# A change to a kernel

A Trainium2 kernel in Tile. Each change is traced through the code before it is run; then its result is given, and at the end why.

## The kernel

This version passes the check below.

~~~python
from collections import deque, namedtuple
from contextlib import ExitStack
import concourse.bass as bass
import concourse.tile as tile
from concourse import mybir
from concourse.bass import ts
from concourse.masks import make_identity
from concourse._compat import with_exitstack
FP = mybir.dt.float32
BF = mybir.dt.bfloat16
I32 = mybir.dt.int32
AF = mybir.ActivationFunctionType
ALU = mybir.AluOpType
AX = mybir.AxisListType
PSUM = bass.MemoryType.PSUM
P = 128
QB = 512
SUPPRESS = 20.0
EPS = 1e-5
Piece = namedtuple("Piece", "run cost")
def spans(total, step):
    return [(a, min(step, total - a)) for a in range(0, total, step)]
@with_exitstack
def tile_cross_attention_stack(ctx: ExitStack, tc: tile.TileContext, t: dict, out: bass.AP):
    nc = tc.nc
    x, cond = t["x"], t["ctx_2048"]
    _, S, C = x.shape
    _, T, CT = cond.shape
    NQ = S // P
    NC = C // P
    NCT = CT // P
    NB = S // QB
    QT = QB // P
    TCH = spans(T, P)
    NT = len(TCH)
    TBK = spans(T, 512)
    NK = len(TBK)
    TAIL, NTAIL = TBK[-1]
    masked_names = ["L0_xattn_", "L2_xattn_", "L3_xattn_"]
    NP = 21
    const = ctx.enter_context(tc.tile_pool(name="const", bufs=1))
    weights = ctx.enter_context(tc.tile_pool(name="weights", bufs=2))
    heads = ctx.enter_context(tc.tile_pool(name="heads", bufs=2))
    probs = ctx.enter_context(tc.tile_pool(name="probs", bufs=NP))
    work = ctx.enter_context(tc.tile_pool(name="work", bufs=2))
    small = ctx.enter_context(tc.tile_pool(name="small", bufs=2))
    dram = ctx.enter_context(tc.tile_pool(name="dram", bufs=1, space=bass.MemoryType.DRAM))
    ps_s = ctx.enter_context(tc.tile_pool(name="ps_s", bufs=1, space=PSUM))
    ps_o = ctx.enter_context(tc.tile_pool(name="ps_o", bufs=1, space=PSUM))
    ps_m = ctx.enter_context(tc.tile_pool(name="ps_m", bufs=1, space=PSUM))
    ident = const.tile([P, P], FP, name="ident")
    make_identity(nc, ident)
    ones = const.tile([P, P], FP, name="ones")
    nc.vector.memset(ones, 1.0)
    banks = ps_s.tile([P, 6, QB], FP, name="s")
    class Banks:
        used = list(range(6))
        def take(self, found):
            for i in found:
                self.used.remove(i)
                self.used.append(i)
        def pair(self, of=(0, 2)):
            i = min(of, key=lambda i: max(self.used.index(i), self.used.index(i + 1)))
            self.take((i, i + 1))
            return banks[:, i : i + 2, :]
        def one(self, of):
            i = next(i for i in self.used if i < of)
            self.take((i,))
            return banks[:, i, :]
    psum = Banks()
    xs = const.tile([P, NB, NC, QB], FP, name="xs")
    x_rows = [probs.tile([P, QT, C], FP, name="p") for _ in range(NB)]
    for b in range(NB):
        nc.scalar.dma_start(
            out=x_rows[b], in_=x[0, ts(b, QB), :].rearrange("(n p) c -> p n c", p=P)
        )
    xT_dram = [dram.tile([NB, P, NC, QB], FP, name=f"xT{l}") for l in range(4)]
    ctxT_dram = dram.tile([P, NCT, T], FP, name="ctxT")
    NL = len(masked_names)
    NTOK = 4 * NL
    def token_numbers():
        idx = const.tile([P, NTOK], I32, name="tok_idx")
        for l, name in enumerate(masked_names):
            for s, which in ((0, "A"), (2, "B")):
                nc.sync.dma_start(
                    out=idx[:, 4 * l + s : 4 * l + s + 2],
                    in_=t[name + "token_indices_" + which]
                    .rearrange("(o s) -> o s", o=1).to_broadcast((P, 2)),
                )
        tok = const.tile([P, NTOK], FP, name="tok")
        nc.vector.tensor_copy(tok, idx)
        wrap = small.tile([P, NTOK], FP, name="wrap", bufs=1)
        nc.vector.tensor_scalar(wrap, tok, 0.0, float(T), ALU.is_lt, ALU.mult)
        nc.vector.tensor_tensor(tok, tok, wrap, ALU.add)
        return tok
    def key_order(tok):
        N = NT + NTAIL
        pos = probs.tile([P, N], FP, name="p")
        nc.gpsimd.iota(
            pos[:, :NT], pattern=[[P, NT]], base=0, channel_multiplier=1,
            allow_small_or_imprecise_dtypes=True,
        )
        nc.gpsimd.iota(
            pos[:, NT:], pattern=[[1, NTAIL]], base=TAIL, channel_multiplier=0,
            allow_small_or_imprecise_dtypes=True,
        )
        square = [P, NTOK, NTOK]
        def across(v):
            return v.rearrange("p (j o) -> p j o", o=1).to_broadcast(square)
        def along(v):
            return v.rearrange("p (o i) -> p o i", o=1).to_broadcast(square)
        before = probs.tile(square, FP, name="p")
        nc.gpsimd.memset(before, 1.0)
        nc.gpsimd.affine_select(
            before, before, pattern=[[1, NTOK], [-1, NTOK]], compare_op=ALU.is_gt, fill=0.0,
            base=0, channel_multiplier=0,
        )
        pair = probs.tile(square, FP, name="p")
        first = const.tile([P, NTOK], FP, name="first")
        keep = small.tile([P, NTOK], FP, name="keep", bufs=1)
        nc.vector.tensor_tensor(pair, across(tok), along(tok), ALU.is_equal)
        nc.vector.tensor_tensor(pair, pair, before, ALU.mult)
        nc.vector.tensor_reduce(first, pair, AX.X, ALU.max)
        nc.vector.tensor_scalar(first, first, 0.0, None, ALU.is_equal)
        nc.vector.scalar_tensor_tensor(first, tok, 0.0, first, ALU.is_ge, ALU.mult)
        nc.vector.scalar_tensor_tensor(first, tok, float(T), first, ALU.is_lt, ALU.mult)
        rank = const.tile([P, NTOK], FP, name="rank")
        nc.vector.tensor_tensor(pair, along(tok), across(tok), ALU.is_lt)
        nc.vector.tensor_tensor(pair, pair, along(first), ALU.mult)
        nc.vector.tensor_reduce(rank, pair, AX.X, ALU.add)
        count = small.tile([P, 1], FP, name="count", bufs=1)
        nc.vector.tensor_reduce(count, first, AX.X, ALU.add)
        where = small.tile([P, NTOK], FP, name="where", bufs=1)
        nc.vector.tensor_tensor(where, tok, rank, ALU.subtract)
        nc.vector.tensor_tensor(where, where, first, ALU.mult)
        nc.vector.tensor_scalar(keep, first, -4.0 * T, 4.0 * T, ALU.mult, ALU.add)
        nc.vector.tensor_tensor(where, where, keep, ALU.add)
        mine = small.tile([P, NTOK], FP, name="mine", bufs=1)
        nc.vector.tensor_tensor(mine, tok, first, ALU.mult)
        wide = [P, N, NTOK]
        def tokens_of(v):
            return v.rearrange("p (o j) -> p o j", o=1).to_broadcast(wide)
        def at_positions(v):
            return v.rearrange("p (n o) -> p n o", o=1).to_broadcast(wide)
        test = probs.tile(wide, FP, name="p")
        src = const.tile([P, N], FP, name="src")
        spec = probs.tile([P, N], FP, name="p")
        place = probs.tile([P, N], FP, name="p")
        nc.vector.tensor_tensor(test, at_positions(pos), tokens_of(where), ALU.is_ge)
        nc.vector.tensor_reduce(src, test, AX.X, ALU.add)
        nc.vector.tensor_tensor(src, src, pos, ALU.add)
        nc.vector.tensor_scalar(place, pos, count, float(T), ALU.add, ALU.subtract)
        nc.vector.scalar_tensor_tensor(src, place, 0.0, src, ALU.is_lt, ALU.mult)
        nc.vector.tensor_tensor(test, at_positions(place), tokens_of(rank), ALU.is_equal)
        nc.vector.tensor_tensor(test, test, tokens_of(mine), ALU.mult)
        nc.vector.tensor_reduce(spec, test, AX.X, ALU.add)
        nc.vector.tensor_tensor(src, src, spec, ALU.add)
        rows = const.tile([P, NT], I32, name="src_rows")
        nc.vector.tensor_copy(rows, src[:, :NT])
        return rows, src[:, NT:]
    def context_slice(c, held):
        a = TCH[c][0]
        n = sum(m for _, m in TCH[c : c + 2])
        ct = work.tile([P, NCT, 2 * P], FP, name="ct", bufs=3)
        nc.sync.dma_start(out=ct[:, :, :n], in_=ctxT_dram[:, :, a : a + n])
        for d in range(len(TCH[c : c + 2])):
            held[c + d] = lambda k, d=d: ct[:, k, d * P : (d + 1) * P]
    def first_context_slice(i):
        tiles = [probs.tile([P, 2, 512], FP, name="p") for _ in range(NCT // 2)]
        a0, n0 = TBK[i]
        for c in range(4 * i, min(4 * i + 4, NT)):
            a, n = TCH[c]
            rows = probs.tile([P, CT], FP, name="p")
            nc.gpsimd.indirect_dma_start(
                out=rows[:n, :], out_offset=None, in_=cond[0],
                in_offset=bass.IndirectOffsetOnAxis(ap=src_rows[:n, c : c + 1], axis=0),
            )
            pt = psum.pair().rearrange("p h (k n) -> p (h k) n", n=P)
            for k in range(NCT):
                nc.tensor.transpose(pt[:, k, :n], rows[:n, ts(k, P)], ident[:n, :n])
            for k, ct in zip(range(0, NCT, 2), tiles):
                to = ct[:, :, a - a0 : a - a0 + n]
                if k:
                    nc.vector.tensor_copy(to, pt[:, k : k + 2, :n])
                else:
                    nc.scalar.copy(to, pt[:, k : k + 2, :n])
        for k, ct in zip(range(0, NCT, 2), tiles):
            nc.sync.dma_start(out=ctxT_dram[:, k : k + 2, a0 : a0 + n0], in_=ct[:, :, :n0])
        return lambda c, k: tiles[k // 2][:, k % 2, TCH[c][0] - a0 : TCH[c][0] - a0 + P]
    RA, RB, RE = 0, 3, 6
    HALVES = (0, 64)
    tail_keys = [const.tile([P, NTAIL], BF, name=f"tail_keys{l}") for l in range(NL)]
    bias_rows = const.tile([P, S], BF, name="bias_rows")
    def three_parts(src, shape, put):
        rest = src
        for i in range(2):
            part = small.tile([P, *shape], BF, name=f"part{i}")
            nc.vector.tensor_copy(part, rest)
            nc.vector.tensor_copy(put(i), part)
            less = small.tile([P, *shape], FP, name=f"less{i}")
            nc.vector.tensor_tensor(less, rest, part, ALU.subtract)
            rest = less
        nc.vector.tensor_copy(put(2), rest)
    def token_rows():
        masks = probs.tile([P, 2, NQ], FP, name="p")
        with nc.allow_non_contiguous_dma(reason="2048 values of a mask, once"):
            nc.sync.dma_start(out=masks[:, 0, :], in_=t["mask_S_fk1"].rearrange("(n p) -> p n", p=P))
            nc.sync.dma_start(out=masks[:, 1, :], in_=t["mask_S_fk0"].rearrange("(n p) -> p n", p=P))
        nc.vector.tensor_scalar(masks, masks, -1.0, 1.0, ALU.mult, ALU.add)
        nc.vector.tensor_scalar(masks, masks, -SUPPRESS, None, ALU.mult)
        bias_cols = probs.tile([P, QT, P], FP, name="p")
        nc.gpsimd.memset(bias_cols, 0.0)
        parts = probs.tile([P, 6, NQ], FP, name="p")
        for m in range(2):
            three_parts(masks[:, m, :], [NQ], lambda i: parts[:, 3 * m + i, :])
        row_of = small.tile([P, 2], FP, name="row_of", bufs=1)
        for j, (r0, r1) in enumerate(((RA, RB), (RB, RE))):
            for h in HALVES:
                nc.vector.tensor_reduce(
                    row_of[h : h + 64, j : j + 1], ident[h : h + 64, h + r0 : h + r1], AX.X, ALU.add
                )
        for b in range(NB):
            for h in HALVES:
                nc.vector.tensor_copy(
                    bias_cols[:, :, h + RA : h + RE],
                    parts[:, :, b * QT : (b + 1) * QT].rearrange("p r q -> p q r"),
                )
            pt = ps_m.tile([P, QT, P], FP, name="pm")
            for q in range(QT):
                nc.tensor.transpose(pt[:, q, :], bias_cols[:, q, :], ident)
            nc.vector.tensor_copy(bias_rows[:, ts(b, QB)], pt.rearrange("p a b -> p (a b)"))
        for l in range(NL):
            marks = probs.tile([P, 2, NTAIL], FP, name="p")
            for to, j in ((0, 0), (1, 2)):
                nc.vector.tensor_scalar(
                    marks[:, to, :], src_tail, tok[:, 4 * l + j : 4 * l + j + 1], None,
                    ALU.is_equal,
                )
                nc.vector.scalar_tensor_tensor(
                    marks[:, to, :], src_tail, tok[:, 4 * l + j + 1 : 4 * l + j + 2],
                    marks[:, to, :], ALU.is_equal, ALU.max,
                )
            only = probs.tile([P, NTAIL], FP, name="p")
            nc.vector.tensor_tensor(only, marks[:, 0, :], marks[:, 1, :], ALU.is_gt)
            nc.vector.tensor_scalar(tail_keys[l], only, row_of[:, 0:1], None, ALU.mult)
            nc.vector.scalar_tensor_tensor(
                tail_keys[l], marks[:, 1, :], row_of[:, 1:2], tail_keys[l], ALU.mult, ALU.add
            )
    bo_of = []
    with nc.allow_non_contiguous_dma(reason="columns of 256 values"):
        for name in masked_names:
            bo_of.append(const.tile([P, NC], FP, name="bo_" + name))
            nc.gpsimd.dma_start(out=bo_of[-1], in_=t[name + "bo"].rearrange("(k p) -> p k", p=P))
    normw = const.tile([P, NC], FP, name="normw")
    with nc.allow_non_contiguous_dma(reason="one column of 256 values"):
        nc.gpsimd.dma_start(out=normw, in_=t["L1_xattn_norm_w"].rearrange("(k p) -> p k", p=P))
    QUARTERS = (0, 32, 64, 96)
    den_rows = const.tile([P, 4], FP, name="den_rows")
    one_row = const.tile([P, 1], FP, name="one_row")
    sel = const.tile([64, 4, 4, 32], FP, name="sel")
    nc.gpsimd.memset(sel, 0.0)
    for h, r in enumerate(QUARTERS):
        nc.gpsimd.tensor_copy(den_rows[:, h : h + 1], ident[:, r + 16 : r + 17])
        nc.gpsimd.tensor_copy(
            sel[:, :, h, :16], ident[:64, :64].rearrange("p (g d) -> p g d", d=16)
        )
    nc.vector.tensor_reduce(one_row, den_rows, AX.X, ALU.add)
    factors = const.tile([P, NB, QB], FP, name="factors")
    class Block:
        pass
    class Masked:
        BLOCKS, HEADS = 8, 2
        SUBS = [(0, 1)]
        def __init__(self, l):
            self.l, self.name = l, masked_names[l]
        def load(self, n):
            u = Block()
            u.layer, u.n = self, n
            u.kT = u.v = None
            u.wq = weights.tile([P, NC, P], FP, name="wq")
            u.wk = weights.tile([P, NCT, P], FP, name="wk", bufs=1)
            u.wv = weights.tile([P, NCT, P], FP, name="wv", bufs=1)
            for to, w in ((u.wq, "Wq"), (u.wk, "Wk"), (u.wv, "Wv")):
                nc.sync.dma_start(
                    out=to,
                    in_=t[self.name + w][:, ts(n, P)].rearrange("(k p) f -> p k f", p=P),
                )
            return u
        def load_wo(self, u):
            u.wo = weights.tile([P, C], FP, name="wo")
            nc.sync.dma_start(out=u.wo, in_=t[self.name + "Wo"][ts(u.n, P), :])
        def projections(self, u):
            def keys(c, ct):
                if u.kT is None:
                    u.kT = heads.tile([P, T], FP, name="kT")
                a, m = TCH[c]
                pk = ps_m.tile([P, QB], FP, name="pm")[:, :m]
                for k in range(NCT):
                    nc.tensor.matmul(
                        pk, u.wk[:, k, :], ct(k)[:, :m], start=(k == 0), stop=(k == NCT - 1)
                    )
                nc.scalar.copy(u.kT[:, a : a + m], pk)
            def values(c, ct):
                if u.v is None:
                    u.v = heads.tile([P, NT, P], FP, name="v")
                m = TCH[c][1]
                pv = ps_m.tile([P, QB], FP, name="pm")[:m, :P]
                for k in range(NCT):
                    nc.tensor.matmul(
                        pv, ct(k)[:, :m], u.wv[:, k, :], start=(k == 0), stop=(k == NCT - 1)
                    )
                nc.scalar.copy(u.v[:m, c, :], pv)
            return keys, values
        def own_keys(self, u):
            return []
        def own_values(self, u):
            return []
        def query_pieces(self, unit):
            xt = unit.transposed_x()
            half = QB // 2
            def queries(j):
                if j == 0:
                    unit.q = heads.tile([P, QB], FP, name="q", bufs=3)
                part = ts(j, half)
                pq = ps_m.tile([P, QB], FP, name="pm")[:, :half]
                for k in range(NC):
                    nc.tensor.matmul(
                        pq, unit.u.wq[:, k, :], xt[:, k, part], start=(k == 0), stop=(k == NC - 1)
                    )
                nc.scalar.mul(unit.q[:, part], pq, 64 ** -0.5)
            return [(7 + j, Piece(lambda j=j: queries(j), 1.0)) for j in range(2)]
    class Grouped:
        BLOCKS = 4
        SUBS = [(0, 1, 2, 3)]
        name = "L1_xattn_"
        ks = vs = None
        def load(self, n):
            u = Block()
            u.layer, u.n = self, n
            u.kT = u.v = None
            if n == 0:
                self.wk = weights.tile([P, NCT, 64], FP, name="wk", bufs=1)
                self.wv = weights.tile([P, NCT, 64], FP, name="wv", bufs=1)
                for to, w in ((self.wk, "wk"), (self.wv, "wv")):
                    nc.sync.dma_start(
                        out=to, in_=t[self.name + w].rearrange("(k p) f -> p k f", p=P)
                    )
            u.wq = weights.tile([P, NC, 4, 32], FP, name="wq")
            nc.gpsimd.memset(u.wq, 0.0)
            with nc.allow_non_contiguous_dma(reason="16 columns of a head at a time"):
                for k in range(NC):
                    nc.sync.dma_start(
                        out=u.wq[:, k, :, :16],
                        in_=t[self.name + "wq"][ts(k, P), ts(n, 64)].rearrange(
                            "p (h d) -> p h d", d=16
                        ),
                    )
            for k in range(NC):
                nc.gpsimd.tensor_scalar(
                    u.wq[:, k], u.wq[:, k], normw[:, k : k + 1], None, ALU.mult
                )
            return u
        def load_wo(self, u):
            u.wo = weights.tile([P, C], FP, name="wo")
            nc.gpsimd.memset(u.wo, 0.0)
            for h, r in enumerate(QUARTERS):
                nc.sync.dma_start(
                    out=u.wo[r : r + 16, :],
                    in_=t[self.name + "wo"][64 * u.n + 16 * h : 64 * u.n + 16 * h + 16, :],
                )
        def projections(self, u):
            if u.n:
                return None
            def keys(c, ct):
                if self.ks is None:
                    self.ks = heads.tile([64, T], FP, name="ks", bufs=1)
                a, m = TCH[c]
                pk = ps_m.tile([P, QB], FP, name="pm")[:64, :m]
                for k in range(NCT):
                    nc.tensor.matmul(
                        pk, self.wk[:, k, :], ct(k)[:, :m], start=(k == 0), stop=(k == NCT - 1)
                    )
                nc.scalar.copy(self.ks[:, a : a + m], pk)
            def values(c, ct):
                if self.vs is None:
                    self.vs = heads.tile([P, NT, 64], FP, name="vs", bufs=1)
                m = TCH[c][1]
                pv = ps_m.tile([P, QB], FP, name="pm")[:m, :64]
                for k in range(NCT):
                    nc.tensor.matmul(
                        pv, ct(k)[:, :m], self.wv[:, k, :], start=(k == 0), stop=(k == NCT - 1)
                    )
                nc.scalar.copy(self.vs[:m, c, :], pv)
            return keys, values
        def own_keys(self, u):
            def spread(a, n):
                if u.kT is None:
                    u.kT = heads.tile([P, T], FP, name="kT")
                pk = ps_m.tile([P, QB], FP, name="pm")[:, :n]
                nc.tensor.matmul(
                    pk, sel[:, u.n].rearrange("p h d -> p (h d)"), self.ks[:, a : a + n],
                    start=True, stop=True,
                )
                nc.scalar.activation(u.kT[:, a : a + n], pk, AF.Identity, bias=one_row)
            return [Piece(lambda a=a, n=n: spread(a, n), n / 512) for a, n in TBK]
        def own_values(self, u):
            def spread():
                u.v = heads.tile([P, NT, 32], FP, name="v")
                nc.gpsimd.memset(u.v, 0.0)
                nc.gpsimd.memset(u.v[:, :, 16:17], 1.0)
                for c0, n, m in ((0, NT - 1, P), (NT - 1, 1, TCH[-1][1])):
                    nc.gpsimd.tensor_copy(
                        u.v[:m, c0 : c0 + n, :16], self.vs[:m, c0 : c0 + n, ts(u.n, 16)]
                    )
            return [Piece(spread, 0.0)]
        def query_pieces(self, unit):
            xt = unit.transposed_x()
            half = QB // 2
            def queries(j):
                if j == 0:
                    unit.q = heads.tile([P, QB], FP, name="q", bufs=3)
                part = ts(j, half)
                pq = ps_m.tile([P, QB], FP, name="pm")[:, :half]
                for k in range(NC):
                    nc.tensor.matmul(
                        pq, unit.u.wq[:, k].rearrange("p h d -> p (h d)"), xt[:, k, part],
                        start=(k == 0), stop=(k == NC - 1),
                    )
                nc.vector.tensor_tensor(unit.q[:, part], pq, factors[:, unit.b, part], ALU.mult)
            return [(7 + j, Piece(lambda j=j: queries(j), 1.0)) for j in range(2)]
    layers = [Masked(0), Grouped(), Masked(1), Masked(2)]
    def first_x(b):
        pt = psum.pair()
        for k in range(NC):
            for q in range(QT):
                nc.tensor.transpose(pt[:, k, ts(q, P)], x_rows[b][:, q, ts(k, P)], ident)
        nc.scalar.copy(xs[:, b, 0, :], pt[:, 0, :])
        nc.vector.tensor_copy(xs[:, b, 1, :], pt[:, 1, :])
    def keep(l, b):
        nc.sync.dma_start(out=xT_dram[l][b], in_=xs[:, b])
    def norm_factors(l, b):
        held = {}
        def squares():
            held["x"] = work.tile([P, NC, QB], FP, name="xT")
            nc.scalar.activation(held["x"], xs[:, b], AF.Square)
        def rms():
            pt = ps_m.tile([P, QT], FP, name="pm")
            for q in range(QT):
                for k in range(NC):
                    nc.tensor.matmul(
                        pt[:, q : q + 1], held["x"][:, k, columns(q)], ones[:, :1],
                        start=(k == 0), stop=(k == NC - 1),
                    )
            by = small.tile([P, 1, QT], FP, name="factor")
            nc.vector.tensor_scalar(by[:, 0, :], pt, 16.0 / C, 16.0 * EPS, ALU.mult, ALU.add)
            nc.scalar.activation(by, by, AF.Sqrt)
            nc.vector.reciprocal(by, by)
            on_all_partitions(by, [(factors[:, b, :], slice(0, 1))])
        return [
            (9, Piece(lambda: keep(l, b), 0.0)), (9, Piece(squares, 0.0)),
            (10, Piece(rms, 1.5)),
        ]
    def rows_out(b):
        pt = psum.pair().rearrange("p h (q c) -> p (h q) c", c=C)
        for q in range(QT):
            for k in range(NC):
                nc.tensor.transpose(pt[:, q, ts(k, P)], xs[:, b, k, ts(q, P)], ident)
        rows = work.tile([P, QT, C], FP, name="ct", bufs=3)
        half = QT // 2
        nc.scalar.copy(rows[:, :half, :], pt[:, :half, :])
        nc.vector.tensor_copy(rows[:, half:, :], pt[:, half:, :])
        for q0 in (0, half):
            nc.sync.dma_start(
                out=out[0, b * QB + q0 * P : b * QB + (q0 + half) * P, :].rearrange(
                    "(n p) c -> p n c", p=P
                ),
                in_=rows[:, q0 : q0 + half, :],
            )
    def columns(q):
        return slice(q, QB, QT)
    def on_all_partitions(cols, to):
        n = cols.shape[1]
        rows = dram.tile([4, P, QT], FP, name="cols", bufs=4)[:n]
        with nc.allow_non_contiguous_dma(reason="1024 values, four at a time"):
            nc.sync.dma_start(out=rows.rearrange("h p q -> p h q"), in_=cols)
        for tile_, heads_ in to:
            src = rows[heads_].rearrange("(o h) p q -> o (h p q)", o=1)
            nc.sync.dma_start(out=tile_, in_=src.to_broadcast(tile_.shape))
    class Unit:
        def __init__(self, l, u, b, sub):
            self.l, self.u, self.b, self.sub = l, u, b, sub
            self.layer = u.layer
            self.pair = self.layer.SUBS[sub]
            self.masked = isinstance(self.layer, Masked)
            self.p = [None] * NT
        def rows(self, h, n=None):
            size = P // len(self.pair)
            return slice(size * h, size * h + (n or size))
        def transposed_x(self):
            if self.masked and self.u.n == 0:
                return xs[:, self.b]
            xt = work.tile([P, NC, QB], FP, name="xT")
            nc.sync.dma_start(out=xt, in_=xT_dram[self.l][self.b])
            return xt
        def masked_scores(self, c):
            a, m = TCH[c]
            s = psum.pair()
            for h in range(2):
                r = self.rows(h)
                nc.tensor.matmul(
                    s[:m, h, :], self.u.kT[r, a : a + m], self.q[r, :],
                    start=True, stop=(a != TAIL),
                )
            if a == TAIL:
                for h in range(2):
                    r = self.rows(h)
                    nc.tensor.matmul(
                        s[:m, h, :], tail_keys[self.layer.l][r, :], bias_rows[r, ts(self.b, QB)],
                        start=False, stop=True,
                    )
            p = self.p[c] = probs.tile([P, 2, QB], FP, name="p")
            nc.scalar.copy(p[:m], s[:m])
            if c == 1:
                self.top = work.tile([P, 2, QB], FP, name="top", bufs=1)
                nc.vector.tensor_tensor(self.top, s, self.p[0], ALU.max)
            elif c:
                nc.vector.tensor_tensor(self.top[:m], s[:m], self.top[:m], ALU.max)
        def row_maxima(self, i, h, s):
            if i == 0 and h == 2:
                self.top = small.tile([P, 4, QT, NK], FP, name="row_top")
            full = QT * (NK - 1)
            r = self.rows(h, 16)
            if i < full:
                q, k = divmod(i, NK - 1)
                todo = [(q, *TBK[k], 0)]
            else:
                todo = [(q, TAIL, NTAIL, q * NTAIL) for q in range(QT)]
            for q, a, n, at in todo:
                nc.tensor.matmul(
                    s[:, at : at + n], self.q[r, columns(q)], self.u.kT[r, a : a + n],
                    start=True, stop=True,
                )
            if i < full:
                nc.vector.tensor_reduce(self.top[:, h, q, k : k + 1], s, AX.X, ALU.max)
            else:
                nc.vector.tensor_reduce(
                    self.top[:, h, :, NK - 1],
                    s[:, : QT * NTAIL].rearrange("p (q k) -> p q k", k=NTAIL), AX.X, ALU.max,
                )
        def maxima(self):
            ntop = small.tile([P, len(self.pair), QT], FP, name="ntop")
            if self.masked:
                pt = psum.pair().rearrange("p h (q k) -> p h q k", k=P)
                for h in range(2):
                    for q in range(QT):
                        nc.tensor.transpose(pt[:, h, q, :], self.top[:, h, columns(q)], ident)
                nc.vector.tensor_reduce(ntop, pt, AX.X, ALU.max, negate=True)
                self.spread = work.tile([P, 2, QB], FP, name="spread", bufs=1)
                on_all_partitions(
                    ntop, [(self.spread.rearrange("n h q -> n (h q)"), slice(0, 2))]
                )
            else:
                nc.vector.tensor_reduce(ntop, self.top, AX.X, ALU.max, negate=True)
                on_all_partitions(
                    ntop,
                    [(self.q[r + 16 : r + 17, :], slice(h, h + 1)) for h, r in enumerate(QUARTERS)],
                )
        def maxima_spread(self):
            self.less = psum.pair((4,))
            nc.scalar.copy(self.less, self.spread)
        def subtract(self, c):
            m = TCH[c][1]
            nc.vector.tensor_tensor(self.p[c][:m], self.p[c][:m], self.less[:m], ALU.add)
        def masked_exp(self, c):
            m = TCH[c][1]
            p = self.p[c]
            nc.scalar.activation(p[:m], p[:m], AF.Exp)
            if c == 0:
                self.sums = work.tile([P, 2, QB], FP, name="sums")
                nc.gpsimd.tensor_copy(self.sums, p)
            else:
                nc.gpsimd.tensor_tensor(self.sums[:m], self.sums[:m], p[:m], ALU.add)
        def grouped_exp(self, c, h, s):
            a, m = TCH[c]
            r = self.rows(h, 17)
            nc.tensor.matmul(
                s[:m], self.u.kT[r, a : a + m], self.q[r, :], start=True, stop=True
            )
            if h % 2 == 0:
                p = probs.tile([P, 2, QB], FP, name="p")
                self.p[c] = (self.p[c] or ()) + (p,)
            nc.scalar.activation(self.p[c][h // 2][:m, h % 2, :], s[:m], AF.Exp)
        def values(self, c, part=None):
            u = self.u
            _, m = TCH[c]
            if c == 0 and not part:
                self.po = ps_o.tile([P, QB], FP, name="po")
            for h in range(len(self.pair)):
                r = self.rows(h)
                if self.masked:
                    to, v, p = self.po[r, :], u.v[:m, c, r], self.p[c][:m, h, :]
                else:
                    at = ts(part, QB // 2)
                    to, v = self.po[r, at], u.v[:m, c, :]
                    p = self.p[c][h // 2][:m, h % 2, at]
                nc.tensor.matmul(
                    to, v, p, start=(c == 0 and not part), stop=(c == NT - 1 and part != 0)
                )
            if c == NT - 1 and part != 0:
                self.oT = work.tile([P, QB], FP, name="oT", bufs=1)
                nc.scalar.copy(self.oT, self.po)
        @property
        def last(self):
            return self.sub == len(self.layer.SUBS) - 1
        def denominators(self):
            rden = small.tile([P, len(self.pair), QT], FP, name="rden")
            if self.masked:
                pt = psum.pair().rearrange("p h (q k) -> p h q k", k=P)
                for h in range(2):
                    for q in range(QT):
                        nc.tensor.transpose(pt[:, h, q, :], self.sums[:, h, columns(q)], ident)
                nc.vector.tensor_reduce(rden, pt, AX.X, ALU.add)
                nc.vector.reciprocal(rden, rden)
            else:
                pd = ps_m.tile([P, QT, 4], FP, name="pm")
                for q in range(QT):
                    nc.tensor.matmul(
                        pd[:, q, :], self.oT[:, columns(q)], den_rows, start=True, stop=True
                    )
                nc.vector.reciprocal(rden, pd.rearrange("p q h -> p h q"))
            self.by = work.tile([P, QB], FP, name="by", bufs=1)
            on_all_partitions(
                rden,
                [(self.by[self.rows(h)], slice(h, h + 1)) for h in range(len(self.pair))],
            )
        def divide(self):
            nc.gpsimd.tensor_tensor(self.oT, self.oT, self.by, ALU.mult)
        def project(self, k):
            py = ps_m.tile([P, QB], FP, name="pm")
            nc.tensor.matmul(py, self.u.wo[:, ts(k, P)], self.oT, start=True, stop=True)
            to = xs[:, self.b, k, :]
            if self.masked and self.u.n == self.layer.BLOCKS - 1:
                bo = bo_of[self.layer.l][:, k : k + 1]
                nc.vector.scalar_tensor_tensor(to, py, bo, to, ALU.add, ALU.add)
            else:
                nc.vector.tensor_tensor(to, py, to, ALU.add)
        def finish(self):
            found = [
                (2 if self.masked else 1, Piece(self.denominators, 1.0)),
                (5, Piece(self.divide, 0.0)),
            ]
            return found + [(7 + k, Piece(lambda k=k: self.project(k), 1.0)) for k in range(NC)]
    blocks = [(l, n) for l, layer in enumerate(layers) for n in range(layer.BLOCKS)]
    tok = token_numbers()
    made = {(0, 0): layers[0].load(0)}
    src_rows, src_tail = key_order(tok)
    units = []
    for i, (l, n) in enumerate(blocks):
        for b in range(NB):
            for sub in range(len(layers[l].SUBS)):
                units.append((i, b, sub))
    of = {}
    def unit_of(k):
        if k not in of:
            i, b, sub = units[k]
            of[k] = Unit(blocks[i][0], made[blocks[i]], b, sub)
        return of[k]
    for b in range(NB):
        first_x(b)
        keep(0, b)
        if b == 0:
            for _, piece in layers[0].query_pieces(unit_of(0)):
                piece.run()
    keys, values = layers[0].projections(made[0, 0])
    for i in range(NK):
        ct = first_context_slice(i)
        for c in range(4 * i, min(4 * i + 4, NT)):
            keys(c, lambda k: ct(c, k))
            values(c, lambda k: ct(c, k))
    layers[0].load_wo(made[0, 0])
    class Pieces:
        def __init__(self):
            self.fill, self.later = deque(), deque()
            self.due = {}
            self.credit = 0.0
        def at(self, step, found):
            for steps, piece in found:
                self.due.setdefault(step + steps, []).append(piece)
        def step(self, step, share, cost):
            self.credit = max(min(self.credit + share - cost, 1.5), -1.5)
            for piece in self.due.pop(step, ()):
                piece.run()
                self.credit -= piece.cost
            while self.fill and self.credit >= self.fill[0].cost / 2:
                piece = self.fill.popleft()
                piece.run()
                self.credit -= piece.cost
        def release(self):
            self.fill.extend(self.later)
            self.later.clear()
        def flush(self):
            self.release()
            while self.fill:
                self.fill.popleft().run()
        def left(self):
            return sum(piece.cost for queue in (self.fill, self.later) for piece in queue)
    pieces = Pieces()
    def start_block(i):
        if i + 1 == len(blocks):
            return
        l, n = blocks[i + 1]
        layer = layers[l]
        nxt = made[l, n] = layer.load(n)
        loads, held = deque(), {}
        def chunks(make, cost):
            def piece(c):
                make(c, held[c])
                if (c % 2 or c == NT - 1) and loads:
                    loads.popleft()()
            loads.extend(lambda c=c: context_slice(c, held) for c in range(0, NT, 2))
            return [Piece(lambda c=c: piece(c), cost(TCH[c][1])) for c in range(NT)]
        makers = layer.projections(nxt)
        first, second = [], []
        if makers:
            first = chunks(makers[0], lambda m: m / P)
            second = chunks(makers[1], lambda m: 1.0)
            for _ in range(3):
                loads.popleft()()
        first += layer.own_keys(nxt)
        second += layer.own_values(nxt)
        grouped = i and not isinstance(layers[blocks[i - 1][0]], Masked)
        (pieces.later if grouped else pieces.fill).extend(first)
        pieces.later.extend(second)
    def after(k):
        i, b, _ = units[k]
        l, n = blocks[i]
        if n + 1 < layers[l].BLOCKS or not of[k].last:
            return []
        if l + 1 == len(layers):
            return [(9, Piece(lambda: rows_out(b), 1.0))]
        if isinstance(layers[l + 1], Masked):
            return [(9, Piece(lambda: keep(l + 1, b), 0.0))]
        return norm_factors(l + 1, b)
    DELAY, LAG = 4, 1
    N = len(units) * NT
    for step in range(N + NT + DELAY + LAG + 16):
        ka, ca = divmod(step, NT)
        kb, cb = divmod(step - NT - DELAY, NT)
        kv, cv = divmod(step - NT - DELAY - LAG, NT)
        scoring = unit_of(ka) if ka < len(units) else None
        exping = of[kb] if 0 <= kb < len(units) else None
        valuing = of[kv] if 0 <= kv < len(units) else None
        if scoring:
            i, b, sub = units[ka]
            place = b * len(scoring.layer.SUBS) + sub
            if place == ca == 0:
                pieces.flush()
                start_block(i)
            if place == 2 and ca == 0 and i + 1 < len(blocks):
                layers[blocks[i + 1][0]].load_wo(made[blocks[i + 1]])
        top = of[ka - 1] if 0 < ka <= len(units) and ca < DELAY else None
        three = not (scoring and scoring.masked) and not (exping and exping.masked)
        singles = 6 if three else 4
        if step == 3:
            token_rows()
        if exping and exping.masked:
            exping.subtract(cb)
        if scoring and scoring.masked:
            scoring.masked_scores(ca)
        if exping and exping.masked:
            exping.masked_exp(cb)
        if top and ca == 0:
            top.maxima()
        if valuing and valuing.masked:
            valuing.values(cv)
        if top and top.masked and ca == DELAY - 1:
            top.maxima_spread()
        for part in range(2):
            for j in range(2):
                if scoring and not scoring.masked:
                    scoring.row_maxima(ca, 2 * (1 - part) + j, psum.one(singles))
                if exping and not exping.masked:
                    exping.grouped_exp(cb, 2 * part + j, psum.one(singles))
            if valuing and not valuing.masked:
                valuing.values(cv, part)
        if scoring and ca == 5 and ka + 1 < len(units):
            ahead = unit_of(ka + 1)
            pieces.at(step - ca, ahead.layer.query_pieces(ahead))
        if valuing and cv == NT - 1:
            pieces.at(step, valuing.finish() + after(kv))
            if units[kv + 1 : kv + 2] and units[kv + 1][0] != units[kv][0]:
                pieces.release()
        share = 0.0
        if scoring:
            units_left = NB * len(scoring.layer.SUBS) - place - ca / NT
            own = 6.0 if scoring.masked else 5.0
            share = (pieces.left() + own * units_left) / (NT * units_left)
        pieces.step(step, share, 1.0 if top and top.masked and ca == 0 else 0.0)
    last = {}
    order = mybir.DependencyInfo(mybir.DependencyClass.NoSync, mybir.DependencyReason.DATA)
    for ins in nc.cur_bb.bb.instructions:
        if ins.engine in (nc.tensor.engine, nc.scalar.engine, nc.vector.engine):
            if ins.engine in last:
                tc.add_manual_dep(ins, last[ins.engine].name, order, reason="written order")
            last[ins.engine] = ins
_PARTS = {
    "L0_xattn_": ["Wq", "Wk", "Wv", "Wo", "bo", "token_indices_A", "token_indices_B"],
    "L1_xattn_": ["wq", "wk", "wv", "wo", "norm_w"],
    "L2_xattn_": ["Wq", "Wk", "Wv", "Wo", "bo", "token_indices_A", "token_indices_B"],
    "L3_xattn_": ["Wq", "Wk", "Wv", "Wo", "bo", "token_indices_A", "token_indices_B"],
}
_INS = ["x", "ctx_2048", "mask_S_fk1", "mask_S_fk0"] + [p + n for p, ns in _PARTS.items() for n in ns]
def kernel(**inputs):
    import numpy as _np
    import concourse.bacc as _bacc
    import concourse.tile as _tile
    from concourse import mybir as _mybir
    from concourse.bass_utils import run_bass_kernel_spmd as _run
    nc = _bacc.Bacc("TRN2", target_bir_lowering=False, num_devices=1)
    arrays, aps = {}, {}
    for name in _INS:
        a = _np.ascontiguousarray(inputs[name])
        arrays[f"in_{name}_dram"] = a
        aps[name] = nc.dram_tensor(
            f"in_{name}_dram", a.shape, _mybir.dt.from_np(a.dtype), kind="ExternalInput"
        ).ap()
    shape = arrays["in_x_dram"].shape
    out = nc.dram_tensor("out_0_dram", shape, _mybir.dt.float32, kind="ExternalOutput").ap()
    with _tile.TileContext(nc) as tc:
        tile_cross_attention_stack(tc, aps, out)
    r = _run(nc, [arrays], core_ids=[0])
    return r.results[0]["out_0_dram"]
~~~

## The check

Each version is built for the chip and then run in the instruction-level simulator with its race detector on. The run must end, and the outputs must be finite and agree with the reference within bounds. A version can fail by a data race, a semaphore race, a deadlock, NaN or inf, wrong values, a read of memory that it has not written, or a refusal by the build. The simulator fills memory that was never written with NaN and refuses most reads of bytes that still belong to an earlier tile. Tile gives a tile its slot at its first write; tiles of one tag take their slots in the order in which the code first writes them, while other ready work may be reordered; a deadlock over slots is found when the kernel is built.

## Change 1, to the kernel above

~~~diff
--- before.py
+++ after.py
@@ -45,29 +45,35 @@
     work = ctx.enter_context(tc.tile_pool(name="work", bufs=2))
     small = ctx.enter_context(tc.tile_pool(name="small", bufs=2))
     dram = ctx.enter_context(tc.tile_pool(name="dram", bufs=1, space=bass.MemoryType.DRAM))
-    ps_s = ctx.enter_context(tc.tile_pool(name="ps_s", bufs=1, space=PSUM))
     ps_o = ctx.enter_context(tc.tile_pool(name="ps_o", bufs=1, space=PSUM))
     ps_m = ctx.enter_context(tc.tile_pool(name="ps_m", bufs=1, space=PSUM))
+    scores_pools = ctx.enter_context(ExitStack())
     ident = const.tile([P, P], FP, name="ident")
     make_identity(nc, ident)
     ones = const.tile([P, P], FP, name="ones")
     nc.vector.memset(ones, 1.0)
-    banks = ps_s.tile([P, 6, QB], FP, name="s")
-    class Banks:
-        used = list(range(6))
-        def take(self, found):
-            for i in found:
-                self.used.remove(i)
-                self.used.append(i)
-        def pair(self, of=(0, 2)):
-            i = min(of, key=lambda i: max(self.used.index(i), self.used.index(i + 1)))
-            self.take((i, i + 1))
-            return banks[:, i : i + 2, :]
-        def one(self, of):
-            i = next(i for i in self.used if i < of)
-            self.take((i,))
-            return banks[:, i, :]
-    psum = Banks()
+    class Scores:
+        turn = 0
+        def by_pairs(self):
+            scores_pools.close()
+            self.pairs = scores_pools.enter_context(tc.tile_pool(name="ps_s", bufs=2, space=PSUM))
+            self.third = scores_pools.enter_context(tc.tile_pool(name="ps_b", bufs=1, space=PSUM))
+            self.banks = None
+        def singly(self):
+            scores_pools.close()
+            self.pairs = self.third = None
+            self.banks = scores_pools.enter_context(tc.tile_pool(name="ps_t", bufs=6, space=PSUM))
+        def pair(self, shape=(2, QB)):
+            return self.pairs.tile([P, *shape], FP, name="s")
+        def b(self):
+            return self.third.tile([P, 2, QB], FP, name="b")
+        def heads(self, three):
+            if self.banks:
+                return [self.banks.tile([P, 1, QB], FP, name="t") for _ in range(2)]
+            self.turn += 1
+            return [self.b() if three and self.turn % 3 == 0 else self.pair()]
+    psum = Scores()
+    psum.by_pairs()
     xs = const.tile([P, NB, NC, QB], FP, name="xs")
     x_rows = [probs.tile([P, QT, C], FP, name="p") for _ in range(NB)]
     for b in range(NB):
@@ -175,7 +181,7 @@
                 out=rows[:n, :], out_offset=None, in_=cond[0],
                 in_offset=bass.IndirectOffsetOnAxis(ap=src_rows[:n, c : c + 1], axis=0),
             )
-            pt = psum.pair().rearrange("p h (k n) -> p (h k) n", n=P)
+            pt = psum.pair((NCT, P))
             for k in range(NCT):
                 nc.tensor.transpose(pt[:, k, :n], rows[:n, ts(k, P)], ident[:n, :n])
             for k, ct in zip(range(0, NCT, 2), tiles):
@@ -461,7 +467,7 @@
             (10, Piece(rms, 1.5)),
         ]
     def rows_out(b):
-        pt = psum.pair().rearrange("p h (q c) -> p (h q) c", c=C)
+        pt = psum.pair((QT, C))
         for q in range(QT):
             for k in range(NC):
                 nc.tensor.transpose(pt[:, q, ts(k, P)], xs[:, b, k, ts(q, P)], ident)
@@ -526,8 +532,6 @@
             elif c:
                 nc.vector.tensor_tensor(self.top[:m], s[:m], self.top[:m], ALU.max)
         def row_maxima(self, i, h, s):
-            if i == 0 and h == 2:
-                self.top = small.tile([P, 4, QT, NK], FP, name="row_top")
             full = QT * (NK - 1)
             r = self.rows(h, 16)
             if i < full:
@@ -540,17 +544,23 @@
                     s[:, at : at + n], self.q[r, columns(q)], self.u.kT[r, a : a + n],
                     start=True, stop=True,
                 )
-            if i < full:
-                nc.vector.tensor_reduce(self.top[:, h, q, k : k + 1], s, AX.X, ALU.max)
+        def row_maximum(self, i, h, s):
+            if i == 0 and h == 2:
+                self.top = small.tile([P, 4, QT, NK], FP, name="row_top")
+            of = slice(h, h + s.shape[1])
+            q, k = divmod(i, NK - 1)
+            if q < QT:
+                nc.vector.tensor_reduce(self.top[:, of, q, k : k + 1], s, AX.X, ALU.max)
             else:
                 nc.vector.tensor_reduce(
-                    self.top[:, h, :, NK - 1],
-                    s[:, : QT * NTAIL].rearrange("p (q k) -> p q k", k=NTAIL), AX.X, ALU.max,
+                    self.top[:, of, :, NK - 1],
+                    s[:, :, : QT * NTAIL].rearrange("p h (q k) -> p h q k", k=NTAIL),
+                    AX.X, ALU.max,
                 )
         def maxima(self):
             ntop = small.tile([P, len(self.pair), QT], FP, name="ntop")
             if self.masked:
-                pt = psum.pair().rearrange("p h (q k) -> p h q k", k=P)
+                pt = psum.pair((2, QT, P))
                 for h in range(2):
                     for q in range(QT):
                         nc.tensor.transpose(pt[:, h, q, :], self.top[:, h, columns(q)], ident)
@@ -566,7 +576,7 @@
                     [(self.q[r + 16 : r + 17, :], slice(h, h + 1)) for h, r in enumerate(QUARTERS)],
                 )
         def maxima_spread(self):
-            self.less = psum.pair((4,))
+            self.less = psum.b()
             nc.scalar.copy(self.less, self.spread)
         def subtract(self, c):
             m = TCH[c][1]
@@ -580,16 +590,19 @@
                 nc.gpsimd.tensor_copy(self.sums, p)
             else:
                 nc.gpsimd.tensor_tensor(self.sums[:m], self.sums[:m], p[:m], ALU.add)
-        def grouped_exp(self, c, h, s):
+        def scores_again(self, c, h, s):
             a, m = TCH[c]
             r = self.rows(h, 17)
             nc.tensor.matmul(
                 s[:m], self.u.kT[r, a : a + m], self.q[r, :], start=True, stop=True
             )
+        def grouped_exp(self, c, h, s):
+            m = TCH[c][1]
             if h % 2 == 0:
                 p = probs.tile([P, 2, QB], FP, name="p")
                 self.p[c] = (self.p[c] or ()) + (p,)
-            nc.scalar.activation(self.p[c][h // 2][:m, h % 2, :], s[:m], AF.Exp)
+            of = slice(h % 2, h % 2 + s.shape[1])
+            nc.scalar.activation(self.p[c][h // 2][:m, of, :], s[:m], AF.Exp)
         def values(self, c, part=None):
             u = self.u
             _, m = TCH[c]
@@ -615,11 +628,17 @@
         def denominators(self):
             rden = small.tile([P, len(self.pair), QT], FP, name="rden")
             if self.masked:
-                pt = psum.pair().rearrange("p h (q k) -> p h q k", k=P)
-                for h in range(2):
-                    for q in range(QT):
-                        nc.tensor.transpose(pt[:, h, q, :], self.sums[:, h, columns(q)], ident)
-                nc.vector.tensor_reduce(rden, pt, AX.X, ALU.add)
+                h = 0
+                for pt in psum.heads(False):
+                    of = range(h, h + pt.shape[1])
+                    pt = pt.rearrange("p h (q k) -> p h q k", k=P)
+                    for h in of:
+                        for q in range(QT):
+                            nc.tensor.transpose(
+                                pt[:, h - of[0], q, :], self.sums[:, h, columns(q)], ident
+                            )
+                    h += 1
+                    nc.vector.tensor_reduce(rden[:, of[0] : h, :], pt, AX.X, ALU.add)
                 nc.vector.reciprocal(rden, rden)
             else:
                 pd = ps_m.tile([P, QT, 4], FP, name="pm")
@@ -743,6 +762,8 @@
         return norm_factors(l + 1, b)
     DELAY, LAG = 4, 1
     N = len(units) * NT
+    grouped = [k for k in range(len(units)) if not isinstance(layers[blocks[units[k][0]][0]], Masked)]
+    grouped_from, grouped_to = (grouped[0] + 1, DELAY), (grouped[-1] + 1, 0)
     for step in range(N + NT + DELAY + LAG + 16):
         ka, ca = divmod(step, NT)
         kb, cb = divmod(step - NT - DELAY, NT)
@@ -759,8 +780,11 @@
             if place == 2 and ca == 0 and i + 1 < len(blocks):
                 layers[blocks[i + 1][0]].load_wo(made[blocks[i + 1]])
         top = of[ka - 1] if 0 < ka <= len(units) and ca < DELAY else None
-        three = not (scoring and scoring.masked) and not (exping and exping.masked)
-        singles = 6 if three else 4
+        if (ka, ca) == grouped_from:
+            psum.singly()
+        if (ka, ca) == grouped_to:
+            psum.by_pairs()
+        three = not (exping and exping.masked)
         if step == 3:
             token_rows()
         if exping and exping.masked:
@@ -776,11 +800,20 @@
         if top and top.masked and ca == DELAY - 1:
             top.maxima_spread()
         for part in range(2):
+            tops = psum.heads(three) if scoring and not scoring.masked else []
+            exps = psum.heads(three) if exping and not exping.masked else []
+            of_tops, of_exps = 2 * (1 - part), 2 * part
+            def bank(tiles, j):
+                return tiles[j][:, 0, :] if len(tiles) == 2 else tiles[0][:, j, :]
             for j in range(2):
-                if scoring and not scoring.masked:
-                    scoring.row_maxima(ca, 2 * (1 - part) + j, psum.one(singles))
-                if exping and not exping.masked:
-                    exping.grouped_exp(cb, 2 * part + j, psum.one(singles))
+                if tops:
+                    scoring.row_maxima(ca, of_tops + j, bank(tops, j))
+                if exps:
+                    exping.scores_again(cb, of_exps + j, bank(exps, j))
+            for j, tile_ in enumerate(tops):
+                scoring.row_maximum(ca, of_tops + j, tile_)
+            for j, tile_ in enumerate(exps):
+                exping.grouped_exp(cb, of_exps + j, tile_)
             if valuing and not valuing.masked:
                 valuing.values(cv, part)
         if scoring and ca == 5 and ka + 1 < len(units):
~~~

### Trace

1. The diff, in its order.
 - Pools: `ps_s` with one six-bank tile goes; `ps_o` and `ps_m` keep one bank each. `scores_pools` is a nested stack. `by_pairs` opens `ps_s` (tag s, bufs=2, two banks a tile) and `ps_b` (tag b, bufs=1, two banks); `singly` opens `ps_t` (tag t, bufs=6, one bank).
 - `first_context_slice`, `rows_out`, `maxima`: the view of a bank pair becomes a tile of the wanted shape.
 - `row_maxima` splits into matmuls and `row_maximum`; `grouped_exp` splits into `scores_again` and the exponential.
 - `maxima_spread` takes `psum.b()`.
 - `denominators` takes `psum.heads(False)`.
 - Main loop: switches at `grouped_from` and `grouped_to`; `three` loses its condition on `scoring`; `heads(three)` feeds both halves of a step.

2. PSUM space. Pair mode: 2 x 2 + 2 + 1 + 1 = 8 banks. Single mode: 6 + 1 + 1 = 8. The Trainium skill gives 8 banks of 2 KiB per partition. Both fit, and the close comes before the reopening, with no PSUM pool opened above the nested stack.

3. Sizes. The comment "2048 values of a mask" gives S = 2048, so NB = 4. In `row_maxima` the tail writes QT*NTAIL columns of one 512-wide bank, so NTAIL is at most 128 and NT = 4(NK-1)+1. T is not printed. NP = 21 bounds it: a masked p tile is scored at step s and used by values at s+NT+5, so NT = 17 would already need 22 slots, since the exponential queues behind the stalled copy on ScalarE. When the grouped layer gives way to a masked one, NT+4 masked tiles plus about four grouped ones are live, which is 21 at NT = 13. NT = 13, NK = 4 is taken.

4. Units. Masked(0): 8 x 4 = 32 units, 0..31. Grouped: 16 units, 32..47. Masked(1) starts at 48. So `grouped_from` = (33, 4) and `grouped_to` = (48, 0).

5. Does a tile outlive its pool at (33, 4)? Unit 31 is exping through (33, 3), so its last `subtract` reads `less` one step earlier. Its `finish` is posted at (33, 4) and `denominators` runs at (33, 6), in single mode: `heads` returns two [P,1,QB] tiles. `of` is range(0,1), then h becomes 1, then range(1,2); both columns of `rden` are reduced. Closed by `h += 1` and `h - of[0]`.

6. At (48, 0) the t tiles of step (47, 12) have had all readers issued within that step. Masked scoring starts with `pair()`, which `by_pairs` has just opened. `rows_out` and masked `maxima` run only in pair mode: the latter last at (32, 0), and again from (49, 0). No handle to a missing pool.

7. Shapes of the split halves. i = 0: q,k = 0,0; i = 5: 1,2; i = 12: q = 4, which is not < QT, so the tail branch. Pair mode: out `[:, of, q, k:k+1]` is [P,2,1] from s [P,2,512]. Single mode: [P,1,1] from [P,1,512]. The tail view is [P,h,4,NTAIL] into [P,h,4]. `row_top` is made at i = 0, h = 2; part 0 starts with `of_tops` = 2 and reaches `row_maximum(0, 2, ...)` in both modes. The exponential reads `s[:m]`, exactly the rows the matmuls wrote. Each operation has one PSUM input, which VectorE allows.

8. Who shares slot b? `less` is taken at `ca == DELAY - 1` and read by `subtract(c)` at the next 13 steps, through ca = 3 of the following unit. Can `heads` ask for b inside that life? While exping is masked, `three` is False, so steps in which subtraction runs are safe. That leaves the step in which `less` is made, when exping is still the previous unit.

9. That step is (49, 3) at the return to masked layers. `top` = unit 48, masked, so `maxima_spread` creates `less` in b. Exping is unit (49*13+3-17) // 13 = 47, cb = 12: grouped. `three = not (exping and exping.masked)` is True. The old line was also false when scoring was masked, limiting `one` to banks 0..3; the new line is not. A b request now depends on `turn % 3`.

10. Turn count. `turn` grows only in pair mode.
 - Masked denominators run at (k+2, 6): units 0..30 are in pair mode, 31 turns.
 - Tops from (32, 0) to (33, 3): 17 steps x 2 = 34 turns, total 65. Exps are empty there.
 - Single mode returns before the increment.
 - Exps from (48, 0) to (49, 3): 17 x 2 = 34 turns, numbers 66..99. Unit 48's denominators come later, at (50, 6).
 Step (49, 3) therefore has turns 98 (part 0) and 99 (part 1). 99 % 3 = 0, so part 1 calls `self.b()`. Were NT 17, the last turns would be 114 and 115, and 114 also hits.

11. Consequence. The new b tile's first write is the TensorE matmul in `scores_again(12, 2, ...)`. With bufs=1 it needs `less` released, which needs all 13 `subtract` calls of unit 48, at (49, 4) to (50, 3). Could those run first? `subtract(0)` at (49, 4) can, on VectorE. Next there, at (49, 4), is `tensor_tensor(self.top..., s...)`, whose s is written by `masked_scores` on TensorE, issued after the blocked matmul. The closing loop adds "written order" edges over TensorE, ScalarE and VectorE instructions, so neither engine can pass its predecessor. `subtract(1)` sits behind that maximum.

12. The cycle: `scores_again` into b -> release of `less` -> `subtract(1)` -> vector maximum of (49, 4) -> `masked_scores` of (49, 4) -> `scores_again`. Nothing depends on timing; the tile order is fixed by the code.

13. Other b uses: between (48, 0) and (49, 2) no `less` is live, so turns 66, 69, ... 96 take b and free it after the exponential. In the first transition, tops use `heads(False)`. Both are sound.

14. Weighing: space, shapes and pool switches hold. One certain fault remains, a b tile requested at (49, 3) while `less`, in the only b slot, has all its subtractions ahead. The forecast is a slot deadlock found when the kernel is built. The residual doubt is the inferred NT.

Verdict before the run: it deadlocks (chance of passing: 4 in 100).

### Result

The version deadlocked.

~~~text
DeadlockException: Deadlock detected!
Tile wo_17171 (needed by I-17172, InstDMACopy from kernel.py::297) is waiting for a slot of tag 'wo' (without tag= or offset=, a tile's tag is its name) of pool 'weights' (bufs=2); all of that tag's slots are held by wo_13297, wo_15356.
Tile wq_17711 (needed by I-17714, InstDMACopy from kernel.py::290) is waiting for a slot of tag 'wq' (without tag= or offset=, a tile's tag is its name) of pool 'weights' (bufs=2); all of that tag's slots are held by wq_14313, wq_16498.
Tile wk_17712 (needed by I-17715, InstDMACopy from kernel.py::290) is waiting for a slot of tag 'wk' (without tag= or offset=, a tile's tag is its name) of pool 'weights' (bufs=1); all of that tag's slots are held by wk_16499.
Tile ct_17020 (needed by I-17021, InstDMACopy from kernel.py::171) is waiting for a slot of tag 'ct' (without tag= or offset=, a tile's tag is its name) of pool 'work' (bufs=3); all of that tag's slots are held by ct_16504, ct_16506, ct_16508.
Tile wv_17713 (needed by I-17716, InstDMACopy from kernel.py::290) is waiting for a slot of tag 'wv' (without tag= or offset=, a tile's tag is its name) of pool 'weights' (bufs=1); all of that tag's slots are held by wv_16500.
Tile xT_18082 (needed by I-18083, InstDMACopy from kernel.py::509) is waiting for a slot of tag 'xT' (without tag= or offset=, a tile's tag is its name) of pool 'work' (bufs=2); all of that tag's slots are held by xT_17567, xT_17839.
Tile b_16978 (needed by I-16979, InstMatmult from kernel.py::596) is waiting for a slot of tag 'b' (without tag= or offset=, a tile's tag is its name) of pool 'ps_b' (bufs=1); all of that tag's slots are held by b_16967.
If the tiles on a line above must be live at the same time, raise bufs= for their tag or give some of them another tag.
  line 862, in kernel: with _tile.TileContext(nc) as tc:
~~~

## Trying a fix

Steps 9 to 12 found this fault. `b_16967`, the only `ps_b` slot, is `less` of unit 48; `b_16978`, needed by `InstMatmult`, is turn 99 at (49, 3). A repair must make `three` false while `less` is created; there `top` is masked but `exping` is not.

~~~diff
--- before.py
+++ after.py
@@ -785,5 +785,6 @@
         if (ka, ca) == grouped_to:
             psum.by_pairs()
-        three = not (exping and exping.masked)
+        spreading = top and top.masked and ca == DELAY - 1
+        three = not (exping and exping.masked) and not spreading
         if step == 3:
             token_rows()
~~~

At (49, 3) both `heads` calls now return `s` pairs, whose earlier readers are already issued. From (49, 4) the masked `exping` keeps `three` false until the last subtraction. A `b` tile taken before (49, 3) is freed by an exponential issued before `less`. No bank or buffer is added. The remaining risk is a fault later in the masked layers or in the values and races after the two pool switches, which the build error hid; that seems small. Chance of passing: 89 in 100.

The patched version passed the check.

The run confirms the forecast: the patched version builds and passes the check, though it was not run on a chip. The patch cures the fault by keeping turn 99 out of `b`. By the trace's count turn 98 already took a pair, so only that one use of the third pair is given up. The other switch needs no mending, since `exping` is masked when its `less` is made. The pool switches passed only together with the rest. The try's sentence that a repair must make `three` false there is too strong: any repair that keeps the `b` slot from being requested at (49, 3) removes this cycle.

## Why change 1 failed

With `bufs=1`, the next tile of a tag gets the slot only after the last use of the tile before it. The build deadlocks when one of those uses must itself wait for the next tile's first write, through data or through the written order that the closing loop sets on TensorE, ScalarE and VectorE. A use that is merely written later, and waits for nothing behind that write, can still run first. Before the change, `three` was false whenever `scoring` was masked, so `one` took banks 0 to 3, and `pair()` stays there by its default. The banks of `pair((4,))` were left to `less`.

On a chip. The build stops while the instructions are being ordered, so no program exists and nothing reaches a chip.

The trace in hindsight. The forecast of step 14 was right. Steps 8 to 12 decided it: the life of `less`, the step (49, 3), the turn count and the cycle through the written order. Recounted: 31 + 34 + 34 = 99, and 99 % 3 = 0. The message settles that b is requested while another b tile holds the slot. NT = 13 in step 3 is an inference from NP = 21, since T is not printed; neither the message nor the pass of the patched version gives it.

To carry over. When a guard on a rotating choice of PSUM tiles is rewritten, list each step in which the long-lived user of a `bufs=1` tag takes its tile, the handover step between layer kinds included, and count whether the rotation can request that tag in that step or before the last read. If it can, ask whether a use of the tile that holds the slot waits for the new tile's first write.
